# A change to a kernel

A Trainium2 kernel in Tile for eight cores. Each change is traced through the code before it is run; then its result is given, and at the end why.

## The inputs

From the reference program:

~~~python
kernel_name = 'mk_adaln_d1_jaxref_r8_be4a76'
~~~

The reference program's inputs, by name, type and shape, before any split over the cores:

~~~text
L0_attn_x: bfloat16 [32, 256, 128]
L0_attn_Wg: bfloat16 [128, 128]
L0_attn_bg: bfloat16 [128]
L0_attn_Wv: bfloat16 [128, 128]
L0_attn_bv: bfloat16 [128]
L0_attn_Wd: bfloat16 [128, 128]
L0_attn_bd: bfloat16 [128]
L0_ffn_gate_w: bfloat16 [8, 128]
L0_ffn_gate_b: bfloat16 [8]
L0_ffn_w1: bfloat16 [8, 128, 512]
L0_ffn_b1: bfloat16 [8, 512]
L0_ffn_w2: bfloat16 [8, 512, 128]
L0_ffn_b2: bfloat16 [8, 128]
L0_c: bfloat16 [32, 128]
L0_wmod: bfloat16 [128, 768]
~~~

## The kernel

This version passes the check below.

~~~python
from concourse import mybir
from concourse.libnrt import (PhysicalAddress, get_dma_mask_from_physical,
                              logical_to_physical_core_id)
F32 = mybir.dt.float32
BF = mybir.dt.bfloat16
ALU = mybir.AluOpType
ACT = mybir.ActivationFunctionType
GROUPS = [list(range(8))]
NB = 4
K = 3
def input_shard_spec():
    ax = ("core_a", "core_b", "hbm")
    return {"L0_attn_x": (ax, None, None), "L0_c": (ax, None)}
ORDER = (
    (58, 0), (109, 0), (65, 0), (88, 0), (95, 0), (69, 0), (71, 0), (77, 0), (90, 0), (89, 0), (59, 0), (1,
    0), (0, 0), (8, 0), (3, 0), (111, 0), (2, 0), (105, 0), (9, 0), (64, 0), (103, 0), (4, 0), (84, 0), (11,
    0), (68, 0), (10, 0), (5, 0), (94, 0), (62, 0), (12, 0), (14, 0), (7, 0), (13, 0), (86, 0), (6, 0), (17,
    0), (22, 0), (25, 0), (106, 0), (15, 0), (30, 0), (23, 0), (18, 0), (16, 0), (82, 0), (24, 0), (19, 0),
    (31, 1), (28, 0), (27, 0), (20, 0), (134, 0), (21, 0), (32, 0), (26, 0), (29, 0), (136, 0), (133, 0), (33,
    0), (35, 0), (34, 0), (135, 0), (37, 0), (290, 0), (39, 0), (44, 0), (36, 0), (112, 0), (38, 0), (81, 0),
    (291, 1), (184, 0), (40, 0), (137, 0), (107, 0), (72, 0), (41, 0), (185, 1), (114, 0), (80, 0), (138, 0),
    (76, 0), (100, 0), (96, 0), (85, 0), (92, 0), (42, 0), (43, 0), (45, 0), (139, 0), (75, 0), (46, 0), (61,
    0), (140, 1), (141, 0), (48, 0), (47, 0), (142, 0), (116, 0), (50, 0), (131, 0), (49, 0), (97, 0), (87,
    0), (143, 1), (51, 0), (115, 0), (187, 0), (52, 0), (132, 1), (145, 0), (53, 0), (146, 0), (63, 0), (91,
    0), (83, 0), (108, 0), (55, 0), (149, 1), (110, 0), (78, 0), (99, 0), (60, 0), (101, 0), (67, 0), (54, 0),
    (151, 0), (189, 0), (186, 0), (144, 0), (56, 0), (237, 0), (188, 0), (152, 0), (104, 0), (57, 1), (238,
    0), (190, 0), (239, 0), (147, 0), (292, 0), (241, 0), (296, 0), (150, 0), (148, 0), (294, 0), (293, 0),
    (316, 0), (318, 0), (191, 0), (320, 0), (297, 0), (153, 0), (298, 0), (299, 0), (117, 0), (74, 0), (73,
    0), (66, 0), (295, 0), (118, 0), (154, 0), (317, 0), (119, 0), (155, 0), (156, 0), (321, 1), (121, 0),
    (319, 0), (157, 0), (322, 0), (300, 0), (158, 0), (323, 0), (301, 0), (159, 0), (120, 0), (304, 0), (160,
    0), (165, 0), (161, 0), (306, 0), (122, 0), (124, 0), (310, 0), (162, 0), (308, 0), (123, 0), (70, 0),
    (113, 0), (163, 0), (79, 0), (125, 0), (309, 0), (93, 0), (102, 0), (98, 0), (126, 0), (324, 0), (302, 0),
    (311, 0), (325, 0), (164, 0), (307, 0), (127, 0), (167, 1), (166, 0), (128, 0), (192, 0), (240, 0), (305,
    0), (193, 0), (168, 0), (326, 1), (129, 0), (312, 0), (194, 0), (169, 0), (313, 0), (130, 0), (242, 0),
    (328, 0), (243, 0), (314, 0), (332, 0), (244, 0), (329, 0), (330, 0), (333, 1), (334, 0), (303, 0), (331,
    0), (170, 0), (342, 0), (171, 0), (348, 0), (335, 0), (172, 0), (346, 0), (315, 0), (173, 0), (349, 1),
    (344, 0), (174, 0), (195, 0), (343, 0), (336, 0), (177, 0), (196, 0), (327, 0), (338, 0), (347, 0), (245,
    0), (339, 0), (175, 0), (337, 0), (176, 0), (246, 0), (345, 0), (197, 0), (178, 0), (198, 0), (199, 0),
    (247, 0), (340, 0), (370, 0), (200, 0), (374, 0), (202, 1), (371, 1), (372, 0), (201, 0), (356, 0), (375,
    0), (358, 0), (373, 1), (350, 0), (204, 0), (352, 0), (357, 0), (203, 0), (353, 0), (205, 0), (362, 0),
    (179, 0), (359, 0), (206, 0), (376, 0), (180, 0), (351, 0), (363, 0), (181, 1), (248, 0), (360, 0), (207,
    0), (208, 0), (377, 0), (209, 0), (249, 0), (210, 0), (251, 0), (361, 0), (211, 0), (252, 0), (378, 0),
    (213, 0), (212, 0), (255, 1), (381, 0), (214, 0), (380, 0), (218, 0), (215, 0), (250, 0), (354, 0), (257,
    0), (384, 0), (216, 0), (386, 0), (253, 0), (388, 0), (385, 0), (387, 1), (390, 0), (254, 0), (379, 0),
    (258, 0), (389, 0), (182, 0), (217, 0), (364, 0), (220, 1), (219, 0), (366, 0), (183, 0), (382, 0), (367,
    0), (391, 0), (341, 0), (365, 0), (256, 0), (221, 0), (368, 1), (392, 0), (222, 0), (394, 0), (259, 0),
    (420, 0), (355, 0), (393, 0), (421, 0), (261, 0), (406, 0), (260, 0), (408, 0), (407, 0), (412, 0), (409,
    1), (223, 0), (369, 0), (410, 0), (413, 0), (262, 0), (224, 0), (263, 0), (422, 0), (411, 0), (265, 0),
    (426, 0), (225, 0), (264, 0), (395, 0), (427, 0), (383, 0), (266, 0), (414, 0), (267, 0), (268, 0), (226,
    0), (415, 0), (271, 0), (396, 0), (424, 0), (227, 0), (423, 0), (434, 0), (269, 0), (425, 1), (440, 0),
    (436, 0), (441, 0), (438, 0), (230, 0), (270, 0), (228, 0), (416, 0), (273, 0), (229, 0), (439, 0), (428,
    0), (231, 0), (429, 0), (272, 0), (232, 0), (431, 0), (435, 0), (397, 0), (233, 0), (274, 0), (417, 0),
    (234, 0), (275, 0), (437, 0), (235, 0), (418, 0), (484, 0), (236, 0), (456, 0), (398, 1), (485, 0), (458,
    0), (457, 1), (460, 0), (459, 0), (462, 0), (399, 1), (470, 0), (461, 1), (472, 0), (471, 0), (488, 0),
    (400, 0), (419, 0), (473, 1), (276, 0), (401, 0), (474, 0), (489, 0), (430, 0), (277, 0), (442, 0), (463,
    0), (279, 0), (443, 0), (278, 0), (432, 0), (444, 0), (280, 0), (445, 0), (475, 0), (283, 0), (281, 0),
    (512, 0), (402, 0), (433, 0), (518, 0), (446, 1), (513, 1), (404, 0), (516, 0), (476, 0), (514, 0), (282,
    0), (403, 0), (519, 1), (490, 0), (517, 0), (447, 0), (464, 0), (465, 0), (284, 0), (477, 0), (405, 0),
    (467, 0), (285, 0), (466, 0), (515, 0), (286, 0), (478, 0), (468, 0), (448, 1), (481, 0), (287, 0), (491,
    0), (479, 0), (288, 0), (449, 1), (480, 0), (289, 0), (486, 0), (482, 0), (498, 0), (487, 0), (450, 0),
    (504, 0), (469, 0), (451, 0), (502, 0), (499, 1), (505, 0), (500, 0), (492, 0), (503, 1), (495, 0), (501,
    0), (494, 0), (483, 0), (493, 0), (506, 0), (452, 0), (496, 0), (507, 0), (509, 0), (454, 0), (508, 0),
    (497, 0), (539, 0), (545, 0), (453, 0), (510, 0), (543, 0), (541, 0), (520, 0), (544, 0), (522, 0), (540,
    1), (455, 0), (542, 0), (521, 0), (546, 1), (511, 0), (523, 0), (553, 0), (557, 0), (524, 0), (555, 0),
    (559, 0), (558, 0), (547, 0), (548, 0), (556, 1), (560, 0), (525, 0), (567, 0), (554, 0), (569, 0), (568,
    1), (570, 0), (573, 0), (561, 0), (550, 0), (574, 0), (562, 0), (549, 0), (571, 0), (537, 0), (526, 1),
    (572, 0), (564, 0), (563, 0), (527, 1), (538, 0), (575, 0), (576, 0), (552, 0), (551, 0), (530, 0), (528,
    0), (577, 0), (566, 1), (578, 0), (531, 0), (532, 0), (565, 0), (580, 1), (529, 0), (533, 0), (579, 0),
    (581, 0), (582, 0), (583, 0), (534, 0), (535, 0), (584, 0), (536, 0), (586, 0), (585, 0), (587, 0),
)
class Planner:
    OUT = {"PE": 200, "ACT": 190, "DVE": 180, "Pool": 110, "SP": 650, "DMA": 300, "LINK": 110}
    def __init__(self):
        self.ops, self.tags, self.ext = [], {}, {}
        self.due, self.step, self.after = 0, 1, 0
    def tag(self, name, bufs):
        self.tags[name] = bufs
    def ready(self, key, t):
        self.ext[key] = t
    def phase(self, due, step=1, after=0):
        self.due, self.step, self.after = due, step, after
    def op(self, options, reads=(), writes=(), alloc=()):
        self.ops.append(dict(opt=options, r=list(reads), w=list(writes), al=list(alloc),
                             p=self.due, nb=self.after, i=len(self.ops)))
        self.due += self.step
    def plan(self):
        ops = self.ops
        last_w, readers, users = {}, {}, {}
        slot_seq = {t: [] for t in self.tags}
        for o in ops:
            o["deps"] = set()
            for k in o["r"]:
                if k in last_w:
                    o["deps"].add(last_w[k])
            for k in o["w"]:
                if k in last_w:
                    o["deps"].add(last_w[k])
                o["deps"].update(readers.get(k, ()))
            for k in o["r"]:
                readers.setdefault(k, []).append(o["i"])
            for k in o["w"]:
                last_w[k], readers[k] = o["i"], []
            o["deps"].discard(o["i"])
            for k in set(o["r"]) | set(o["w"]):
                users.setdefault(k, set()).add(o["i"])
        end, eng_of, free, order, todo = {}, {}, {}, [], list(ops)
        def slot_ready(o):
            t = 0
            for tag, key in o["al"]:
                seq = slot_seq[tag]
                n = len(seq) - self.tags[tag]
                if n >= 0:
                    for u in users[seq[n]]:
                        if u not in end:
                            return None
                        t = max(t, end[u] + 100)
            return t
        while todo:
            cands = []
            for o in todo:
                if any(d not in end for d in o["deps"]):
                    continue
                s = slot_ready(o)
                if s is None:
                    continue
                base = max([s, o["nb"]] + [self.ext.get(k, 0) for k in o["r"]])
                pick = None
                for (e, d, fn) in o["opt"]:
                    d0 = d
                    rd = base
                    for q in o["deps"]:
                        lat = self.OUT[eng_of[q]]
                        if eng_of[q] == e and e in ("PE", "SP"):
                            lat = 0
                        rd = max(rd, end[q] + lat)
                    st = max(rd, free.get(e, 0))
                    if e == "PE":
                        d = d * (0.833 if st < 15500 else 0.53) + 10 + (60 if rd > free.get(e, 0) else 0)
                    if pick is None or st + d < pick[0]:
                        pick = (st + d, st, e, (o["i"], o["opt"].index((e, d0, fn))))
                cands.append((pick[1], o["p"], o, pick))
            assert cands, "planner stuck: " + str([(o["w"], o["al"]) for o in todo[:8]])
            best = None
            for e in {c[3][2] for c in cands}:
                mine = [c for c in cands if c[3][2] == e]
                t0 = min(c[0] for c in mine)
                c = min((c for c in mine if c[0] <= t0 + 40), key=lambda c: c[1])
                if best is None or (c[0], c[1]) < (best[0], best[1]):
                    best = c
            st, _, o, (en, _, e, fn) = best
            end[o["i"]], eng_of[o["i"]], free[e] = en, e, en
            for tag, key in o["al"]:
                slot_seq[tag].append(key)
            order.append((st, len(order), fn, e, en, o["w"]))
            todo.remove(o)
        order.sort(key=lambda q: (q[0], q[1]))
        self.order = order
        return [q[2] for q in order]
def kernel(tc, ins, outs):
    nc = tc.nc
    with (
        tc.sbuf_pool(name="const", bufs=1) as cp,
        tc.sbuf_pool(name="hid", bufs=1) as hp,
        tc.sbuf_pool(name="prod", bufs=1) as pp,
        tc.psum_pool(name="ps", bufs=6) as pf,
        tc.psum_pool(name="ps_y", bufs=2) as py,
    ):
        every = cp.tile([128, 2, 8, 256], BF, name="every")
        near = [cp.tile([128, 3, 256], BF, name=f"near{i}") for i in range(2)]
        far = [cp.tile([128, 4, 256], BF, name=f"far{i}") for i in range(2)]
        mine = cp.tile([128, NB, 256], BF, name="mine")
        for t in near + far:
            nc.vector.memset(t[:], 0.0)
        with tc.collective(replica_groups=GROUPS, shared_outs=[every[:]] + [t[:] for t in near + far], sems=6) as cc:
            body(tc, nc, ins, outs[0], cp, hp, pp, py, pf, every, near, far, mine, cc)
def body(tc, nc, ins, out, cp, hp, pp, py, pf, every, near, far, mine, cc):
    P = Planner()
    P.tag("ps", 6)
    P.tag("y", 2)
    T = {}
    def sb(key, shape, dt=F32):
        T[key] = cp.tile(shape, dt, name=key)
        return T[key]
    def fe_tile(key, shape, dt=F32):
        T[key] = pf.tile(shape, dt, name=key, tag="ps")
        return T[key]
    V, G, A, PE = nc.vector, nc.gpsimd, nc.scalar, nc.tensor
    x = ins["L0_attn_x"]
    xr = x.rearrange("b (p j) d -> p b j d", j=2)
    xall = sb("xall", [128, NB, 2, 128], BF)
    crow = sb("crow", [4, 128], BF)
    rowa = sb("rowa", [3, 128], BF)
    rowb = sb("rowb", [40, 128], BF)
    wmod = sb("wmod", [128, 768], BF)
    W = sb("W", [128, 3, 128], BF)
    w1 = sb("w1", [128, 8, 512], BF)
    w2 = sb("w2", [128, 32, 128], BF)
    b2 = sb("b2", [16, 2, 128], BF)
    gbias = sb("gbias", [1, 8], BF)
    ident = sb("ident", [128, 128], BF)
    zero = sb("zero", [128, 128], BF)
    ones = sb("ones", [1, 128], BF)
    mhalf = sb("mhalf", [128, 2])
    dummy = sb("dummy", [1, 2])
    w1d = ins["L0_ffn_w1"].rearrange("e d h -> d e h")
    w2d = ins["L0_ffn_w2"].rearrange("e (c h) o -> h (e c) o", h=128)
    with tc.manual_schedule():
        V.memset(dummy[:], 0.0)
        V.memset(ident[:], 0.0)
        V.memset(zero[:], 0.0)
        V.memset(ones[:], 1.0)
        V.memset(mhalf[:], -0.5)
        V.memset(b2[:], 0.0)
        A.dma_start(out=crow[:], in_=ins["L0_c"][:, :])
        A.activation(dummy[:, 1:2], dummy[:, 0:1], ACT.Tanh)
        G.affine_select(out=ident[:], in_=ident[:], compare_op=ALU.not_equal, fill=1.0, base=0,
                        pattern=[[-1, 128]], channel_multiplier=1)
        sp = nc.sync
        sp.dma_start(out=xall[:, 0], in_=xr[:, 0])
        sp.dma_start(out=wmod[:], in_=ins["L0_wmod"][:, :])
        for i, nm in enumerate(("d", "v", "g")):
            sp.dma_start(out=W[:, i, :], in_=ins[f"L0_attn_W{nm}"][:, :])
        for i, nm in enumerate(("d", "v", "g")):
            sp.dma_start(out=rowa[i:i + 1, :], in_=ins[f"L0_attn_b{nm}"].rearrange("(o d) -> o d", o=1))
        sp.dma_start(out=xall[:, 1], in_=xr[:, 1])
        sp.dma_start(out=rowb[0:32, :], in_=ins["L0_ffn_b1"].rearrange("e (c h) -> (e c) h", h=128))
        sp.dma_start(out=rowb[32:40, :], in_=ins["L0_ffn_gate_w"][:, :])
        sp.dma_start(out=gbias[:], in_=ins["L0_ffn_gate_b"].rearrange("(o e) -> o e", o=1))
        for j in range(2):
            sp.dma_start(out=b2[8 * j:8 * j + 8, j, :], in_=ins["L0_ffn_b2"][:, :])
        for q in range(4):
            sp.dma_start(out=w1[:, 2 * q:2 * q + 2, :], in_=w1d[:, 2 * q:2 * q + 2, :])
            sp.dma_start(out=w2[:, 8 * q:8 * q + 8, :], in_=w2d[:, 8 * q:8 * q + 8, :])
            if q == 0:
                sp.dma_start(out=xall[:, 2:4], in_=xr[:, 2:4])
        for k, t in dict(x0=2300, c=2660, wmod=3400, W0=3600, W1=3950, W2=4350, rowa=5200, x1=5700,
                         rowb=6500, gbias=6700, b2=7100, x2_in=10000, x3=10000).items():
            P.ready(k, t)
        P.ready("zero", 900)
        for e in range(8):
            P.ready(f"w1_{e}", (8200, 10800, 13000, 15200)[e // 2])
            P.ready(f"w2_{e}", (9700, 12300, 14500, 16700)[e // 2])
        def stats(src, skey, nm, extra_nmr):
            st, mv = sb(f"st{nm}", [128, 2, 6]), sb(f"mv{nm}", [128, 2, 2])
            rs, ve, nmr = sb(f"rs{nm}", [128, 2]), sb(f"ve{nm}", [128, 2]), sb(f"nmr{nm}", [128, 2])
            for j in range(2):
                P.op([("DVE", 202, lambda j=j: V.bn_stats(st[:, j, :], src()[:, j, :]))],
                     [skey[j]] + [k for k in ("x2x0",) if nm == "b0"], [f"st{nm}{j}"])
            for j in range(2):
                P.op([("DVE", 75, lambda j=j: V.bn_aggr(mv[:, j, :], st[:, j, :]))], [f"st{nm}{j}"], [f"mv{nm}{j}"])
            P.op([("DVE", 71, lambda: V.tensor_scalar(ve[:], mv[:, :, 1], 1e-5, None, ALU.add))],
                 [f"mv{nm}0", f"mv{nm}1"], [f"ve{nm}"])
            P.op([("Pool", 664, lambda: G.tensor_tensor(rs[:], ve[:], mhalf[:], ALU.pow))], [f"ve{nm}"], [f"rs{nm}"])
            if extra_nmr:
                P.op([("DVE", 75, lambda: V.scalar_tensor_tensor(nmr[:], mv[:, :, 0], -1.0, rs[:], ALU.mult, ALU.mult))],
                     [f"rs{nm}", f"mv{nm}0", f"mv{nm}1"], [f"nmr{nm}"])
            return mv, rs, nmr
        def normalize(src, skey, dst, dkey, nm, mv, rs, nmr, fast, dve_ns):
            for j in range(2):
                if fast:
                    P.op([("DVE", dve_ns, lambda j=j: V.tensor_scalar(
                        dst[:, j, :], src()[:, j, :], mv[:, j, 0:1], rs[:, j:j + 1], ALU.subtract, ALU.mult))],
                        [skey, f"rs{nm}", f"mv{nm}{j}"], [f"{dkey}{j}"])
                else:
                    P.op([("Pool", 420, lambda j=j: G.tensor_scalar(
                        dst[:, j, :], src()[:, j, :], rs[:, j:j + 1], nmr[:, j:j + 1], ALU.mult, ALU.add)),
                          ("DVE", dve_ns, lambda j=j: V.tensor_scalar(
                        dst[:, j, :], src()[:, j, :], rs[:, j:j + 1], nmr[:, j:j + 1], ALU.mult, ALU.add))],
                        [skey, f"nmr{nm}"], [f"{dkey}{j}"])
        def ln1(b):
            xn = sb(f"xn{b}", [128, 2, 128], BF)
            xk = {0: "x0", 1: "x1", 2: "x2_in", 3: "x3"}[b]
            src = lambda: xall[:, b]
            mv, rs, nmr = stats(src, [xk, xk], f"a{b}", b > 0)
            normalize(src, xk, xn, f"xn{b}_", f"a{b}", mv, rs, nmr, b == 0, 223)
        def setup_mod():
            cTf = {}
            th, sl = sb("th", [128, 4]), sb("sl", [128, 4])
            shl = sb("shl", [128, 2, 4], BF)
            ctb = sb("ctb", [128, 4])
            def ct():
                t = fe_tile("cT", [128, 4], BF)
                PE.transpose(t[:], crow[:], ident[0:4, 0:4])
            P.op([("PE", 30, ct)], ["c"], ["cT"], [("ps", "cT")])
            P.op([("ACT", 100, lambda: A.activation(th[:], T["cT"][:], ACT.Tanh, scale=0.5))], ["cT"], ["th"])
            P.op([("DVE", 75, lambda: V.scalar_tensor_tensor(shl[:, 0], th[:], 1.0, T["cT"][:], ALU.add, ALU.mult))],
                 ["th", "cT"], ["shi"])
            P.op([("DVE", 75, lambda: V.scalar_tensor_tensor(sl[:], th[:], 1.0, T["cT"][:], ALU.add, ALU.mult))],
                 ["th", "cT"], ["sl"])
            P.op([("DVE", 73, lambda: V.tensor_tensor(shl[:, 1], sl[:], shl[:, 0], ALU.subtract))],
                 ["sl", "shi"], ["slo"])
            def mm(ks, key):
                t = fe_tile(key, [128, len(ks), 4])
                for n, k in enumerate(ks):
                    for i in range(2):
                        PE.matmul(t[:, n, :], lhsT=wmod[:, k * 128:(k + 1) * 128], rhs=shl[:, i],
                                  start=(i == 0), stop=(i == 1))
            P.op([("PE", 140, lambda: mm((1, 0), "modA"))], ["shi", "slo", "wmod"], ["modA"], [("ps", "modA")])
            P.op([("PE", 260, lambda: mm((4, 3, 2, 5), "modB"))], ["shi", "slo", "wmod"], ["modB"], [("ps", "modB")])
            sc1, sh1 = sb("sc1", [128, 4]), sb("sh1", [128, 4])
            sc2, sh2 = sb("sc2", [128, 4]), sb("sh2", [128, 4])
            P.op([("DVE", 71, lambda: V.tensor_scalar(sc1[:], T["modA"][:, 0, :], 0.5, 1.0, ALU.mult, ALU.add))],
                 ["modA"], ["sc1"])
            P.op([("DVE", 71, lambda: V.tensor_scalar(sh1[:], T["modA"][:, 1, :], 0.5, None, ALU.mult))],
                 ["modA"], ["sh1"])
        def warm(n):
            for i in range(n):
                def mm(i=i):
                    if i == 0:
                        T["warm"] = py.tile([128, 4, 128], F32, name="warm", tag="y")
                    PE.matmul(T["warm"][:, 0, :], lhsT=zero[:], rhs=zero[:], start=True, stop=True)
                t = 1800 + i * 110 if i < 30 else 5100 + (i - 30) * 270
                P.phase(t, 0, t)
                P.op([("PE", 128, mm)], ["zero"] + (["warm0"] if i else []), [f"warm{i}"], [("y", "warm0")] if i == 0 else [])
        def setup_w():
            wT = sb("wT", [128, 3, 128], BF)
            def tr():
                t = fe_tile("wTp", [128, 3, 128], BF)
                for i in range(3):
                    PE.transpose(t[:, i, :], W[:, i, :], ident[:])
            P.op([("PE", 384, tr)], ["W0", "W1", "W2"], ["wTp"], [("ps", "wTp")])
            P.op([("ACT", 371, lambda: A.copy(wT[:], T["wTp"][:]))], ["wTp"], ["wT"])
            bh = sb("bh", [128, 3])
            bvc = sb("bvc", [128, 1])
            def tb():
                t = fe_tile("rT", [128, 4], BF)
                PE.transpose(t[:, 0:3], rowa[:], ident[0:3, 0:3])
            P.op([("PE", 128, tb)], ["rowa"], ["rT"], [("ps", "rT")])
            P.op([("DVE", 70, lambda: V.tensor_scalar(bh[:], T["rT"][:, 0:3], 0.5, None, ALU.mult))], ["rT"], ["bh"])
            P.op([("DVE", 70, lambda: V.tensor_copy(bvc[:], T["rT"][:, 1:2]))], ["rT"], ["bvc"])
        def setup_mod2():
            sc2, sh2 = T["sc2"], T["sh2"]
            ta, tb = sb("ta", [128, 2, 4]), sb("tb", [128, 2, 4])
            hgab, hgl = sb("hgab", [128, 2, 4]), sb("hgl", [128, 2, 4], BF)
            mB = lambda: T["modB"][:, 2:4, :]
            P.op([("DVE", 73, lambda: V.tensor_scalar(tb[:], mB(), 0.0, 0.5, ALU.is_ge, ALU.subtract))], ["modB"], ["tb"])
            P.op([("DVE", 73, lambda: V.tensor_tensor(ta[:], tb[:], mB(), ALU.mult))], ["modB", "tb"], ["ta"])
            P.op([("DVE", 73, lambda: V.scalar_tensor_tensor(hgab[:], ta[:], 0.25, tb[:], ALU.max, ALU.mult))],
                 ["ta", "tb"], ["hgab"])
            P.op([("DVE", 71, lambda: V.tensor_scalar(sc2[:], T["modB"][:, 0, :], 0.5, 1.0, ALU.mult, ALU.add))],
                 ["modB"], ["sc2"])
            P.op([("DVE", 71, lambda: V.tensor_scalar(sh2[:], T["modB"][:, 1, :], 0.5, None, ALU.mult))],
                 ["modB"], ["sh2"])
            sga = sb("sga", [128, 4])
            P.op([("DVE", 71, lambda: V.tensor_scalar(sga[:], hgab[:, 0], -0.5, None, ALU.mult))], ["hgab"], ["sga"])
            P.op([("DVE", 71, lambda: V.tensor_copy(hgl[:, 0], hgab[:, 1]))], ["hgab"], ["hgl0"])
            P.op([("DVE", 71, lambda: V.tensor_tensor(hgl[:, 1], hgab[:, 1], hgl[:, 0], ALU.subtract))],
                 ["hgab", "hgl0"], ["hgl"])
        def setup_late():
            b1c, gwT = sb("b1c", [128, 32]), sb("gwT", [128, 8], BF)
            def tr():
                t = fe_tile("rbT", [128, 40], BF)
                PE.transpose(t[:], rowb[:], ident[0:40, 0:40])
            P.op([("PE", 128, tr)], ["rowb"], ["rbT"], [("ps", "rbT")])
            P.op([("DVE", 98, lambda: V.tensor_copy(b1c[:], T["rbT"][:, 0:32]))], ["rbT"], ["b1c"])
            P.op([("DVE", 70, lambda: V.tensor_copy(gwT[:], T["rbT"][:, 32:40]))], ["rbT"], ["gwT"])
        h2 = sb("h2", [128, NB * 2, 128], BF)
        g = sb("g", [128, NB * 2, 8])
        acc = sb("acc", [128, NB * 2, 128])
        x2 = sb("x2", [128, NB * 2, 128])
        gbB = sb("gbB", [128, NB, 128])
        def fe(b):
            cs = slice(2 * b, 2 * b + 2)
            sc1, sh1, sc2, sh2 = (T[k] for k in ("sc1", "sh1", "sc2", "sh2"))
            wT, bh, bvc, sga = T["wT"], T["bh"], T["bvc"], T["sga"]
            h1 = sb(f"h1{b}", [128, 2, 128], BF)
            tha, av = (sb(f"{n}{b}", [128, 256]) for n in ("tha", "av"))
            vb = sb(f"vb{b}", [128, 2, 128])
            uu, ss = (sb(f"{n}{b}", [128, 256]) for n in ("uu", "ss"))
            thg, sgg = (sb(f"{n}{b}", [128, 2, 128]) for n in ("thg", "sgg"))
            yy, xn2 = (sb(f"{n}{b}", [128, 2, 128], BF) for n in ("yy", "xn2"))
            xn = T[f"xn{b}"]
            tim = lambda ap: ap.rearrange("d (p j) -> d p j", j=2)
            chk = lambda ap: ap.rearrange("d j p -> d p j")
            def tr():
                t = fe_tile(f"xT{b}", [128, 2, 128], BF)
                for j in range(2):
                    PE.transpose(t[:, j, :], xn[:, j, :], ident[:])
            P.op([("PE", 256, tr)], [f"xn{b}_0", f"xn{b}_1"], [f"xT{b}"], [("ps", f"xT{b}")])
            P.op([("DVE", 319, lambda: V.tensor_scalar(h1[:], T[f"xT{b}"][:], sc1[:, b:b + 1], sh1[:, b:b + 1],
                                                       ALU.mult, ALU.add)),
                  ("ACT", 452, lambda: A.activation(h1[:], T[f"xT{b}"][:], ACT.Identity, bias=sh1[:, b:b + 1],
                                                    scale=sc1[:, b:b + 1]))],
                 [f"xT{b}", "sc1", "sh1"], [f"h1{b}"])
            def mmz(i, key, n, k):
                if k == 0:
                    fe_tile(key, [128, n, 2, 128])
                PE.matmul(T[key][:, k], lhsT=wT[:, i, :], rhs=h1[:], start=True, stop=True)
            if b == 0:
                zs = [(f"z{q}{b}", f"z{q}{b}", 1, 0) for q in "dvg"]
            else:
                zs = [(f"zd{b}", f"zd{b}", 1, 0), (f"zvg{b}", f"zvg{b}", 2, 0), (f"zvg{b}", f"zvg{b}b", 2, 1)]
            for i, (tk, key, n, k) in enumerate(zs):
                P.op([("PE", 256, lambda i=i, tk=tk, n=n, k=k: mmz(i, tk, n, k))],
                     [f"h1{b}", "wT"] + ([tk] if k else []), [key], [("ps", tk)] if k == 0 else [])
            zv = lambda: T[zs[1][0]][:, zs[1][3]]
            zg = lambda: T[zs[2][0]][:, zs[2][3]]
            kv, kg = zs[1][1], zs[2][1]
            vdep = [kv, kg] if b else [kv]
            P.op([("ACT", 358, lambda: A.activation(tim(tha[:]), chk(T[f"zd{b}"][:, 0]), ACT.Tanh, bias=bh[:, 0:1], scale=0.5))],
                 [f"zd{b}", "bh"], [f"tha{b}"])
            P.op([("Pool", 363, lambda: G.tensor_scalar(av[:], tha[:], 0.5, 0.5, ALU.mult, ALU.add))],
                 [f"tha{b}"], [f"av{b}"])
            vbo = [("DVE", 335, lambda: V.tensor_scalar(vb[:], zv(), bvc[:], None, ALU.add))]
            if b:
                vbo.append(("ACT", 358, lambda: A.activation(vb[:], zv(), ACT.Identity, bias=bvc[:])))
            P.op(vbo, vdep + ["bvc"], [f"vb{b}"])
            P.op([("DVE", 335, lambda: V.scalar_tensor_tensor(tim(uu[:]), tim(tha[:]), 1.0, chk(vb[:]),
                                                              ALU.subtract, ALU.mult))],
                 [f"vb{b}", f"tha{b}"], [f"uu{b}"])
            P.op([("ACT", 358, lambda: A.activation(thg[:], zg(), ACT.Tanh, bias=bh[:, 2:3], scale=0.5))],
                 [kg, "bh"] + ([f"vb{b}", kv] if b else []), [f"thg{b}"])
            P.op([("Pool", 527, lambda: G.tensor_scalar(sgg[:], thg[:], sga[:, b:b + 1], sga[:, b:b + 1], ALU.mult, ALU.add))],
                 [f"thg{b}", "sga"], [f"sgg{b}"])
            P.op([("DVE", 582, lambda: V.tensor_tensor_scan(ss[:], av[:], uu[:], 0.0, ALU.mult, ALU.add))],
                 [f"av{b}", f"uu{b}"], [f"ss{b}"])
            for j in range(2):
                P.op([("DVE", 202, lambda j=j: V.tensor_tensor(yy[:, j, :], sgg[:, j, :], tim(ss[:])[:, :, j], ALU.mult))],
                     [f"sgg{b}", f"ss{b}"], [f"yy{b}{j}"])
            def mx():
                PE.matmul(T[f"x2p{b}"][:], lhsT=ident[:], rhs=xall[:, b], start=True, stop=False)
            def my(j):
                PE.matmul(T[f"x2p{b}"][:, j, :], lhsT=yy[:, j, :], rhs=ident[:], start=False, stop=(j == 1))
            def mx2(j):
                if j == 0:
                    fe_tile(f"x2p{b}", [128, 2, 128])
                if b and j == 0:
                    mx()
                my(j)
            def mxx():
                fe_tile(f"x2p{b}", [128, 2, 128])
                mx()
            if b == 0:
                P.op([("PE", 256, mxx)], ["x0", "zg0"], ["x2x0"], [("ps", "x2x0")])
                for j in range(2):
                    P.op([("PE", 128, lambda j=j: my(j))], [f"yy{b}{j}", "x2x0"] + ([f"x2p{b}0"] if j else []), [f"x2p{b}{j}"])
            else:
                for j in range(2):
                    P.op([("PE", 128 if j else 384, lambda j=j: mx2(j))], [f"yy{b}{j}"] + ([f"x2p{b}0"] if j else []),
                         [f"x2p{b}{j}"], [("ps", f"x2p{b}0")] if j == 0 else [])
            src = lambda: T[f"x2p{b}"]
            mv, rs, nmr = stats(src, [f"x2p{b}1", f"x2p{b}1"], f"b{b}", b > 0)
            P.op([("ACT", 264, lambda: A.copy(x2[:, cs, :], T[f"x2p{b}"][:]))], [f"x2p{b}0", f"x2p{b}1", f"stb{b}0", f"stb{b}1"] + (["x2x0"] if b == 0 else []), [f"x2{b}"])
            if b == 0:
                normalize(src, "x2x0", xn2, f"xn2{b}_", f"b{b}", mv, rs, nmr, True, 319)
            else:
                normalize(lambda: x2[:, cs, :], f"x2{b}", xn2, f"xn2{b}_", f"b{b}", mv, rs, nmr, False, 256)
            def tr2():
                t = fe_tile(f"x2T{b}", [128, 2, 128], BF)
                for j in range(2):
                    PE.transpose(t[:, j, :], xn2[:, j, :], ident[:])
            P.op([("PE", 256, tr2)], [f"xn2{b}_0", f"xn2{b}_1"], [f"x2T{b}"], [("ps", f"x2T{b}")])
            P.op([("DVE", 319, lambda: V.tensor_scalar(h2[:, cs, :], T[f"x2T{b}"][:], sc2[:, b:b + 1], sh2[:, b:b + 1],
                                                       ALU.mult, ALU.add)),
                  ("ACT", 452, lambda: A.activation(h2[:, cs, :], T[f"x2T{b}"][:], ACT.Identity, bias=sh2[:, b:b + 1],
                                                    scale=sc2[:, b:b + 1]))],
                 [f"x2T{b}", "sc2", "sh2"], [f"h2{b}"])
        def gates(b):
            cs = slice(2 * b, 2 * b + 2)
            gwT = T["gwT"]
            mx, dl, mk, ex, em = (sb(f"{n}{b}", [128, 2, 8]) for n in ("mx", "dl", "mk", "ex", "em"))
            sm, ri = sb(f"sm{b}", [128, 2]), sb(f"ri{b}", [128, 2])
            def mm():
                t = fe_tile(f"lg{b}", [128, 2, 8])
                for j in range(2):
                    PE.matmul(t[:, j, :], lhsT=h2[:, 2 * b + j, :], rhs=gwT[:], start=True, stop=False)
                    PE.matmul(t[:, j, :], lhsT=ones[:], rhs=gbias[:], start=False, stop=True)
            P.op([("PE", 300, mm)], [f"h2{b}", "gwT", "gbias"], [f"lg{b}"], [("ps", f"lg{b}")])
            lg = lambda: T[f"lg{b}"]
            P.op([("DVE", 146, lambda: [V.max(mx[:, j, :], lg()[:, j, :]) for j in range(2)])], [f"lg{b}"], [f"mx{b}"])
            P.op([("DVE", 85, lambda: V.tensor_tensor(dl[:], lg()[:], mx[:, :, 0:1].to_broadcast([128, 2, 8]), ALU.subtract))],
                 [f"lg{b}", f"mx{b}"], [f"dl{b}"])
            P.op([("DVE", 85, lambda: V.tensor_tensor(mk[:], lg()[:], mx[:, :, 1:2].to_broadcast([128, 2, 8]), ALU.is_ge))],
                 [f"lg{b}", f"mx{b}"], [f"mk{b}"])
            P.op([("ACT", 107, lambda: A.activation(ex[:], dl[:], ACT.Exp))], [f"dl{b}"], [f"ex{b}"])
            P.op([("DVE", 85, lambda: V.tensor_reduce(sm[:], ex[:], mybir.AxisListType.X, ALU.add))], [f"ex{b}"], [f"sm{b}"])
            P.op([("DVE", 81, lambda: V.reciprocal(ri[:], sm[:]))], [f"sm{b}"], [f"ri{b}"])
            P.op([("Pool", 176, lambda: G.tensor_tensor(em[:], ex[:], mk[:], ALU.mult))], [f"ex{b}", f"mk{b}"], [f"em{b}"])
            P.op([("DVE", 85, lambda: V.scalar_tensor_tensor(
                g[:, cs, :], em[:], 2.0, ri[:].unsqueeze(2).to_broadcast([128, 2, 8]), ALU.mult, ALU.mult))],
                [f"em{b}", f"ri{b}"], [f"g{b}"])
        def gb_rows(b):
            hgl = T["hgl"]
            def mm():
                t = fe_tile(f"gbp{b}", [128, 128])
                for k in range(2):
                    PE.matmul(t[:], lhsT=hgl[:, k, b:b + 1].to_broadcast([128, 128]), rhs=ident[:],
                              start=(k == 0), stop=(k == 1))
            P.op([("PE", 256, mm)], ["hgl"], [f"gbp{b}"], [("ps", f"gbp{b}")])
            P.op([("DVE", 198, lambda: V.tensor_copy(gbB[:, b, :], T[f"gbp{b}"][:])),
                  ("ACT", 200, lambda: A.copy(gbB[:, b, :], T[f"gbp{b}"][:]))], [f"gbp{b}"], [f"gbB{b}"])
        def b2_term(b):
            cs = slice(2 * b, 2 * b + 2)
            gbf, gT = sb(f"gbf{b}", [128, 2, 8], BF), sb(f"gT{b}", [16, 128], BF)
            P.op([("DVE", 77, lambda: V.tensor_copy(gbf[:], g[:, cs, :]))], [f"g{b}"], [f"gbf{b}"])
            def tr():
                t = fe_tile(f"gTp{b}", [16, 128], BF)
                PE.transpose(t[:], gbf[:].rearrange("p j e -> p (j e)"), ident[:])
            P.op([("PE", 128, tr)], [f"gbf{b}"], [f"gTp{b}"], [("ps", f"gTp{b}")])
            P.op([("ACT", 158, lambda: A.copy(gT[:], T[f"gTp{b}"][:])),
                  ("DVE", 198, lambda: V.tensor_copy(gT[:], T[f"gTp{b}"][:]))], [f"gTp{b}"], [f"gT{b}"])
            def mm():
                t = fe_tile(f"b2p{b}", [128, 2, 128])
                for j in range(2):
                    PE.matmul(t[:, j, :], lhsT=gT[:], rhs=b2[:, j, :], start=True, stop=True)
            P.op([("PE", 256, mm)], [f"gT{b}", "b2"], [f"b2p{b}"], [("ps", f"b2p{b}")])
            P.op([("ACT", 264, lambda: A.copy(acc[:, cs, :], T[f"b2p{b}"][:])),
                  ("DVE", 335, lambda: V.tensor_copy(acc[:, cs, :], T[f"b2p{b}"][:]))], [f"b2p{b}"], [f"acc{b}"])
        def expert(e, b0, nb, mode="acc"):
            n = nb * 256
            cs = slice(2 * b0, 2 * (b0 + nb))
            bs = range(b0, b0 + nb)
            u = f"{b0}_{e}"
            b1c = T["b1c"]
            for c in range(4):
                k = e * 4 + c
                def l1(c=c):
                    if c == 0:
                        T[f"hid{u}"] = hp.tile([128, 4, n], BF, name=f"hid{u}")
                    t = T[f"zp{u}_{c}"] = pf.tile([128, 512], F32, name=f"zp{u}_{c}", tag="ps")
                    PE.matmul(t[:, 0:n], lhsT=w1[:, e, c * 128:(c + 1) * 128],
                              rhs=h2[:, cs, :].rearrange("d j p -> d (j p)"), start=True, stop=True)
                al = [("ps", f"zp{u}_{c}")]
                P.op([("PE", n, l1)], [f"h2{b}" for b in bs] + [f"w1_{e}"] + ([f"hid{u}"] if c else []),
                     [f"zp{u}_{c}"] + ([f"hid{u}"] if c == 0 else []), al)
                P.op([("ACT", 571 if nb == 2 else 358, lambda c=c, k=k: A.activation(
                    T[f"hid{u}"][:, c, 0:n], T[f"zp{u}_{c}"][:, 0:n], ACT.Relu, bias=b1c[:, k:k + 1])),
                    ("DVE", 658 if nb == 2 else 392, lambda c=c, k=k: V.tensor_scalar(
                        T[f"hid{u}"][:, c, 0:n], T[f"zp{u}_{c}"][:, 0:n], b1c[:, k:k + 1], 0.0, ALU.add, ALU.max))],
                    [f"zp{u}_{c}", "b1c", f"hid{u}"], [f"hid{u}_{c}"])
            for j in range(2 * nb):
                def l2(j=j):
                    if j == 0:
                        T[f"yp{u}"] = py.tile([128, 4, 128], F32, name=f"yp{u}", tag="y")
                    for c in range(4):
                        PE.matmul(T[f"yp{u}"][:, j, :], lhsT=T[f"hid{u}"][:, c, j * 128:(j + 1) * 128],
                                  rhs=w2[:, 4 * e + c, :], start=(c == 0), stop=(c == 3))
                P.op([("PE", 512, l2)], [f"hid{u}_{c}" for c in range(4)] + [f"w2_{e}", f"hid{u}"] + ([f"yp{u}"] if j else []),
                     [f"yp{u}" if j == 0 else f"yp{u}_{j}"], [("y", f"yp{u}")] if j == 0 else [])
            ykeys = [f"yp{u}"] + [f"yp{u}_{j}" for j in range(1, 2 * nb)]
            if mode == "acc":
                def mulg():
                    t = T[f"pr{u}"] = pp.tile([128, 2 * nb, 128], F32, name=f"pr{u}")
                    V.tensor_tensor(t[:, 0:2 * nb], T[f"yp{u}"][:, 0:2 * nb],
                                    g[:, cs, e:e + 1].to_broadcast([128, 2 * nb, 128]), ALU.mult)
                def mulga():
                    t = T[f"pr{u}"] = pp.tile([128, 2 * nb, 128], F32, name=f"pr{u}")
                    for j in range(2 * nb):
                        A.activation(t[:, j, :], T[f"yp{u}"][:, j, :], ACT.Copy, scale=g[:, 2 * b0 + j, e:e + 1])
                P.op([("DVE", 602 if nb == 2 else 335, mulg), ("ACT", 505 * nb, mulga)], ykeys + [f"g{b}" for b in bs], [f"pr{u}"])
                P.op([("Pool", 1217 if nb == 2 else 679, lambda: G.tensor_tensor(
                    acc[:, cs, :], acc[:, cs, :], T[f"pr{u}"][:, 0:2 * nb], ALU.add))],
                    [f"pr{u}"] + [f"acc{b}" for b in bs], [f"acc{b}" for b in bs])
            else:
                b = b0
                for j in range(2):
                    P.op([("DVE", 260, lambda j=j: V.scalar_tensor_tensor(
                        T[f"tl{u}"][:, j, :], T[f"yp{u}"][:, j, :], g[:, 2 * b + j, e:e + 1], gbB[:, b, :],
                        ALU.mult, ALU.mult))],
                        [ykeys[j], ykeys[0], f"g{b}", f"gbB{b}"], [f"tl{u}{j}"])
        od = out.rearrange("(r b) (p j) d -> b p r j d", r=8, j=2)
        def p2p(b):
            sems = cc.sems[b:b + 2] if b == 2 else cc.sems[b + 1:b + 3]
            n, f = near[b - 2], far[b - 2]
            for arm in tc.SwitchCoreId([mybir.EngineType.Pool], n=128):
                rank = arm.logical % 8
                phys = [logical_to_physical_core_id(arm.logical - rank + r, arm.node_id_4, trn_type="TRN2")
                        for r in range(8)]
                if rank:
                    pa = PhysicalAddress.from_phys(phys[0], node_id=arm.node_id_4)
                    cc.remote_dma(n[:, rank - 1, :] if rank < 4 else f[:, rank - 4, :], mine[:, b, :],
                                  remote_sem=sems[rank // 4], pid=pa.pnc, routing_id=pa.rid,
                                  dma_engine_mask=get_dma_mask_from_physical(phys[rank], phys[0]))
                else:
                    cc.wait_entry_barrier(synchronizes=[n[:], f[:]])
                    for sem, lo, hi, t in ((sems[0], 1, 4, n), (sems[1], 4, 8, f)):
                        cc.wait_inc(sem, sum(bin(get_dma_mask_from_physical(phys[r], phys[0])).count("1")
                                             for r in range(lo, hi)), acquire=[t[:]])
        def out_part(b, q, eng):
            r0, r1 = ((1, 4), (4, 8))[q]
            t = (near, far)[q][b - 2]
            eng.dma_start(out=od[b][:, r0:r1].rearrange("p r j d -> p r (j d)"), in_=t[:])
        def own_part(b, eng):
            eng.dma_start(out=od[b][:, 0].rearrange("p j d -> p (j d)"), in_=mine[:, b, :])
        def send(b):
            if b == 2:
                P.op([("SP", 400, lambda: own_part(b, nc.sync))], [f"mine{b}"], [f"outo{b}"])
                P.op([("DMA", 200, None)], [f"outo{b}"], [f"outp{b}"])
                P.op([("Pool", 350, lambda: p2p(b))], [f"mine{b}"], [f"tx{b}"])
                P.op([("DMA", 300, None)], [f"tx{b}"], [f"in{b}0"])
                P.op([("LINK", 1600, None)], [f"tx{b}"], [f"in{b}1"])
                for q in range(2):
                    P.op([("SP", 400, lambda q=q: out_part(b, q, nc.sync))], [f"in{b}{q}"], [f"outi{b}{q}"])
                    P.op([("DMA", (600, 800)[q], None)], [f"outi{b}{q}"], [f"out{b}{q}"])
                return
            def tx():
                cc.remote_dma_broadcast_einops(every[:, b], mine[:, b, :], remote_sem=cc.sems[b],
                                               repeat="R p f -> S p R f")
                cc.wait_inc(cc.sems[b], 16, acquire=[every[:, b]])
            P.op([("Pool", 100, tx)], [f"mine{b}"], [f"tx{b}"])
            P.op([("DMA", 1500, None)], [f"tx{b}"], [f"every{b}"])
            for q in range(2):
                P.op([("SP", 400, lambda q=q: nc.sync.dma_start(
                    out=od[b][:, 4 * q:4 * q + 4].rearrange("p r j d -> p r (j d)"),
                    in_=every[:, b, 4 * q:4 * q + 4, :]))], [f"every{b}"], [f"outi{b}{q}"])
                P.op([("DMA", 800, None)], [f"outi{b}{q}"], [f"out{b}{q}"])
        def send_last():
            b = NB - 1
            own_part(b, nc.scalar)
            p2p(b)
            out_part(b, 0, nc.sync)
            out_part(b, 1, nc.scalar)
        def finish(b):
            cs = slice(2 * b, 2 * b + 2)
            t = sb(f"fin{b}", [128, 2, 128])
            P.op([("DVE", 335, lambda: V.tensor_tensor(t[:], acc[:, cs, :], gbB[:, b, :].unsqueeze(1).to_broadcast([128, 2, 128]), ALU.mult)),
                  ("Pool", 679, lambda: G.tensor_tensor(t[:], acc[:, cs, :], gbB[:, b, :].unsqueeze(1).to_broadcast([128, 2, 128]), ALU.mult))],
                 [f"acc{b}", f"gbB{b}"], [f"fin{b}"])
            m = lambda: mine[:, b, :].rearrange("p (j o) -> p j o", j=2)
            P.op([("DVE", 335, lambda: V.tensor_tensor(m(), t[:], x2[:, cs, :], ALU.add)),
                  ("Pool", 679, lambda: G.tensor_tensor(m(), t[:], x2[:, cs, :], ALU.add))],
                 [f"fin{b}", f"x2{b}"], [f"mine{b}"])
            send(b)
        def finish_last(b, early, late):
            cs = slice(2 * b, 2 * b + 2)
            for e in early:
                P.phase(P.due + 1000, 0)
                expert(e, b, 1)
            t, base = sb(f"fin{b}", [128, 2, 128]), sb(f"base{b}", [128, 2, 128])
            P.op([("DVE", 335, lambda: V.tensor_tensor(t[:], acc[:, cs, :], gbB[:, b, :].unsqueeze(1).to_broadcast([128, 2, 128]), ALU.mult))],
                 [f"acc{b}", f"gbB{b}"], [f"fin{b}"])
            P.op([("DVE", 335, lambda: V.tensor_tensor(base[:], t[:], x2[:, cs, :], ALU.add))],
                 [f"fin{b}", f"x2{b}"], [f"base{b}0", f"base{b}1"])
            for i, e in enumerate(late):
                u = f"{b}_{e}"
                sb(f"tl{u}", [128, 2, 128])
                P.phase(P.due + 1000, 0)
                expert(e, b, 1, mode="late")
                fin = i == len(late) - 1
                for j in range(2):
                    def add(j=j, u=u, fin=fin):
                        dst = mine[:, b, j * 128:(j + 1) * 128] if fin else base[:, j, :]
                        V.tensor_tensor(dst, T[f"tl{u}"][:, j, :], base[:, j, :], ALU.add)
                    def addp(j=j, u=u, fin=fin):
                        dst = mine[:, b, j * 128:(j + 1) * 128] if fin else base[:, j, :]
                        G.tensor_tensor(dst, T[f"tl{u}"][:, j, :], base[:, j, :], ALU.add)
                    P.op([("DVE", 202, add), ("Pool", 410, addp)], [f"tl{u}{j}", f"base{b}{j}"],
                         [f"mine{b}" if j == 0 else f"mine{b}_1"] if fin else [f"base{b}{j}"])
        t0 = 14000
        one, two = 1250, 2250
        need = [t0, t0 + K * one]
        need.append(need[1] + (8 - K) * two)
        need.append(need[2] + K * two)
        P.phase(0)
        ln1(0)
        setup_mod()
        setup_w()
        setup_mod2()
        fe(0)
        warm(56)
        P.phase(7000)
        setup_late()
        for b in range(NB):
            n = need[b]
            if b:
                P.phase(n - 11500, 100, n - 16000)
                ln1(b)
                P.phase(n - 10000, 400, n - 14000)
                fe(b)
            P.phase(n + 500, 100)
            gates(b)
            P.phase(n + 2500, 100)
            b2_term(b)
            P.phase(8500 + 100 * b, 0, 5500)
            gb_rows(b)
        t = t0
        for e in range(K):
            P.phase(t, 0)
            expert(e, 0, 1)
            t += one
        for e in range(K, 8):
            P.phase(t, 0)
            expert(e, 0, 2)
            t += two
        P.phase(t + 3000)
        finish(0)
        for e in range(K):
            P.phase(t, 0)
            expert(e, 1, 2)
            t += two
        P.phase(t + 3000)
        finish(1)
        for e in range(K, 8):
            P.phase(t, 0)
            expert(e, 2, 2)
            t += two
        P.phase(t)
        finish(2)
        P.phase(t, 50)
        finish_last(3, range(K - 3), range(K - 3, K))
        P.op([("Pool", 250, None)], ["mine3", "mine3_1", "tx0", "tx1", "tx2"], ["txl"])
        P.op([("DMA", 300, None)], ["txl"], ["in30"])
        P.op([("LINK", 1600, None)], ["txl"], ["in31"])
        P.op([("SP", 400, None)], ["in30"], ["outi30"])
        P.op([("DMA", 600, None)], ["outi30"], ["out30"])
        P.op([("SP", 400, None)], ["in31"], ["outi31"])
        P.op([("DMA", 800, None)], ["outi31", "out30", "outp2"] + [f"out{b}{q}" for b in range(3) for q in range(2)], ["end"])
        for i, k in ORDER or P.plan():
            fn = P.ops[i]["opt"][k][2]
            if fn is not None:
                fn()
    send_last()
~~~

## The check

Each version is built for the chip and then run in the instruction-level simulator with its race detector on. The run must end, and the outputs must be finite and agree with the reference within bounds. A version can fail by a data race, a semaphore race, a deadlock, NaN or inf, wrong values, a read of memory that it has not written, or a refusal by the build. The simulator fills memory that was never written with NaN and refuses most reads of bytes that still belong to an earlier tile. Tile gives a tile its slot at its first write; tiles of one tag take their slots in the order in which the code first writes them, while other ready work may be reordered; a deadlock over slots is found when the kernel is built. The race detector takes semaphore waits and drains, with what follows from them, as order. Queue order serves between TensorE's matmuls and transposes, except in the row-tile case below; on another engine it does not order a compute instruction's write after an earlier compute instruction's read, whatever the distance. It also counts as data races, when nothing orders them, two engines on one PSUM bank and 32-partition quadrant, reads included; two matmuls from different row tiles of one tiling mode into one bank and quadrant; and two Pool instructions in which different Q7 cores both read or both write the same 16 partitions, the cores being counted from each operand's start partition. A wait on an engine's compute instruction covers its earlier compute instructions. Most reads of SBUF or PSUM bytes last written under another tensor's name are refused, padding included.

## Change 1, to the kernel above

~~~diff
--- before.py
+++ after.py
@@ -169,8 +169,6 @@
         near = [cp.tile([128, 3, 256], BF, name=f"near{i}") for i in range(2)]
         far = [cp.tile([128, 4, 256], BF, name=f"far{i}") for i in range(2)]
         mine = cp.tile([128, NB, 256], BF, name="mine")
-        for t in near + far:
-            nc.vector.memset(t[:], 0.0)
         with tc.collective(replica_groups=GROUPS, shared_outs=[every[:]] + [t[:] for t in near + far], sems=6) as cc:
             body(tc, nc, ins, outs[0], cp, hp, pp, py, pf, every, near, far, mine, cc)
 def body(tc, nc, ins, out, cp, hp, pp, py, pf, every, near, far, mine, cc):
@@ -215,6 +213,8 @@
         A.activation(dummy[:, 1:2], dummy[:, 0:1], ACT.Tanh)
         G.affine_select(out=ident[:], in_=ident[:], compare_op=ALU.not_equal, fill=1.0, base=0,
                         pattern=[[-1, 128]], channel_multiplier=1)
+        for t in near + far:
+            G.memset(t[:].bitcast(F32) if hasattr(t[:], "bitcast") else t[:], 0.0)
         sp = nc.sync
         sp.dma_start(out=xall[:, 0], in_=xr[:, 0])
         sp.dma_start(out=wmod[:], in_=ins["L0_wmod"][:, :])
~~~

### Trace

1. The diff, hunk by hunk.
 - Hunk 1 removes `for t in near + far: nc.vector.memset(t[:], 0.0)`, which stood before `tc.collective(...)`. It touched four tiles: near0 and near1 [128,3,256] BF, far0 and far1 [128,4,256] BF.
 - Hunk 2 adds, inside `tc.manual_schedule()` after the `affine_select` on ident and before the sync loads, four memsets on `G` (Pool), each through an fp32 bitcast if the AP has one. No semaphore, tag, PSUM bank or size changes.

2. Are the bytes covered? near has 3*256*2 = 1536 bytes per partition, viewed as fp32 [128,3,128]: 3*128*4 = 1536. far has 2048 bytes, viewed as [128,4,128]. The last dimension, 256, is even, so every bf16 pair makes one whole word. Zero has the same bits in both dtypes, so the later bf16 reads see 0.0. If `bitcast` were absent, the `hasattr` branch falls back to the bf16 form. Coverage is complete under the same tile names.

3. Is the operand legal on Pool? The tiles come from `cp`, an SBUF pool. The Trainium skill bars GpSimd only from PSUM and lists memset among its operations. For fp32 the start must be a multiple of 4. SBUF tiles are padded to 32-byte units, so the bitcast start is aligned. The operand is legal.

4. Who reads near and far first? `out_part(2, 0)` does `eng.dma_start(... in_=t[:])` on every rank. On ranks 1 to 7 nothing arrives in their own near0, so the memset is what makes it finite. It still precedes every read in program order, and Tile tracks the Pool write to the SP and ACT reads. Ranks 1 to 7 send out zeros, as before.

5. Is naming a tile in `shared_outs` before its first write a fault? Before, near and far were written first; now they are not. `every[:]` stands in the same list and has no write before the collective; its first writer is the broadcast inside. The four tiles are now in that position. How the builder treats a local engine write to a shared output inside the collective is not printed.

6. Can a peer's remote write land on rank 0 before rank 0's memset? The old memset ended before collective entry; the new one comes after it, so an entry signal alone might not cover it. Trace block 2 on rank 1: `cc.remote_dma(n[:, 0, :], mine[:, 2, :], ...)` in `p2p(2)`. Its `send(2)` comes after `send(0)` and `send(1)`, whose `tx` runs `remote_dma_broadcast_einops(every[:, b], ...)` and then `cc.wait_inc(cc.sems[b], 16, acquire=[every[:, b]])`. The full 16 needs the share of all eight senders, rank 0 included.

7. Is rank 0's broadcast after its memset? It sends `mine[:, 0, :]`, which needs x2, acc and gbB; acc comes from `G.tensor_tensor` accumulations and the gates use Pool's `em`. These are Pool instructions far behind the memsets, and other engines wait on them: `g` on DVE reads `em`, `pr` reads `g`. A wait on an engine's compute instruction covers its earlier compute instructions, so the memsets are complete before mine[0] exists. The chain is: rank 0's memset, a later Pool op, DVE, mine[0], the broadcast, rank 1's sems[0] at 16, then rank 1's p2p(2). In ORDER the tx ops are 386 region entries ahead of the last blocks' work, and `p2p(3)` in `send_last` is last of all. That `wait_inc` holds the Pool stream is inferred from its placement beside the Pool sends.

8. Correction to step 7: the "386 region" figure is not derived from the op numbering and is dropped. The order rests on the data: the `expert` loops for blocks 0 and 1 are declared and timed before `finish(2)`, and p2p(2) needs mine[2].

9. On rank 0 itself: `cc.wait_entry_barrier(synchronizes=[n[:], f[:]])` and `wait_inc(..., acquire=[t[:]])` name the same tiles on Pool, so local tracking sees the memset as an earlier write. The semaphore counts for sems[2:4] and sems[4:6] are untouched.

10. Neighbours on Pool: `affine_select` touches ident, the memsets touch four distinct tiles, and all start at partition 0, so each Q7 core keeps its own 16 partitions. The removed DVE memsets carried no wait that later code needs: dummy, ident, zero and ones are written separately. The memsets only delay Pool's first `pow`.

11. Weighing: the riskiest access is the new Pool write to near0 against a peer's remote write. It is closed by `cc.wait_inc(cc.sems[b], 16, ...)` on the earlier broadcasts. What remains open is whether the collective accepts or orders a local write made after entry. The forecast is a pass, with a data race as the main alternative.

Verdict before the run: it passes the check (chance of passing: 69 in 100).

### Result

The version failed with a data race.

~~~text
concourse.bass_interp.WorkerRaceCondition: Worker process crashed during simulation: 1 (exit code 1)
Worker 1 raised bass_rust.RaceCondition: Multi-core race on near0_110: prior op issued by core 0, current op issued by core 2 (detected on core 0)
WRITE(near0_110) without proper synchronization with prior op WRITE(near0_110) which is core 0 Pool instruction #7, but this WRITE is only synchronized with core 0 Pool instructions through #4.
Prior Instruction I-146 :  PL Memset wait:S[DMAHOSTGEN0_88]>=16 out=[dt.float32@near0_110_set:[[384, 128], [1, 384]]] mode=Const constant=0  layer=timed_kernel
Current Instruction I-1315 :  PL RemoteDMAHostgenTriggerAnt wait:S[monotonic_255]>=R[Pool_monotonic_255_cnt] out=[dt.bfloat16@near0_110_set+256:[[768, 128], [1, 256]]] in=[dt.bfloat16@mine_114_set+512:[[1024, 128], [1, 256]]] local_sem_update=SyncUpdate(sync_type='semaphore', id=122, ant_name='DMAHOSTGEN3_88', update_mode='sem-add-imm', update_value=16, update_reg=None) dma_engine_masks=[65535] alu_ops=[0] n_srcs=[1] n_dsts=[1] dst_core_ids=[4] dst_routing_ids=[0] dst_write_sems=[103] dst_write_sem_names=['collective_2_88'] src_core_ids=[256] src_read_sems=[256] src_read_sem_names=['']  layer= [cut]
Prior Instruction Traceback:
File "kernel.py", line 173, in kernel
body(tc, nc, ins, outs[0], cp, hp, pp, py, pf, every, near, far, mine, cc)
File "kernel.py", line 217, in body
G.memset(t[:].bitcast(F32) if hasattr(t[:], "bitcast") else t[:], 0.0)
Current Instruction Traceback:
File "kernel.py", line 173, in kernel
body(tc, nc, ins, outs[0], cp, hp, pp, py, pf, every, near, far, mine, cc)
File "kernel.py", line 711, in body
fn()
~~~

## Trying a fix

The current WRITE is core 2's `cc.remote_dma` in `p2p(2)`: near0 at +256 is `n[:, rank - 1, :]` for rank 2, the source `mine` at +512 is block 2, and collective_2 is `sems[0]`. The prior WRITE is core 0's `G.memset`, Pool #7, while the sender is ordered only behind core 0's Pool #4. The added loop stands inside `tc.collective`, so core 0's entry signal no longer covers the zeroing. Steps 6 and 7 closed this gap with `cc.wait_inc(cc.sems[b], 16, ...)`, but that call only declares a count: it holds later accesses to `every[:, b]`, not core 2's send from `mine`. The other three tiles have the same slip. The zeroing must precede entry for all four. Pool can still do it there, in fp32 words; blocking waits would hold later sends as well.

~~~diff
--- before.py
+++ after.py
@@ -170,4 +170,6 @@
         far = [cp.tile([128, 4, 256], BF, name=f"far{i}") for i in range(2)]
         mine = cp.tile([128, NB, 256], BF, name="mine")
+        for t in near + far:
+            nc.gpsimd.memset(t[:].bitcast(F32) if hasattr(t[:], "bitcast") else t[:], 0.0)
         with tc.collective(replica_groups=GROUPS, shared_outs=[every[:]] + [t[:] for t in near + far], sems=6) as cc:
             body(tc, nc, ins, outs[0], cp, hp, pp, py, pf, every, near, far, mine, cc)
@@ -214,6 +216,4 @@
         G.affine_select(out=ident[:], in_=ident[:], compare_op=ALU.not_equal, fill=1.0, base=0,
                         pattern=[[-1, 128]], channel_multiplier=1)
-        for t in near + far:
-            G.memset(t[:].bitcast(F32) if hasattr(t[:], "bitcast") else t[:], 0.0)
         sp = nc.sync
         sp.dma_start(out=xall[:, 0], in_=xr[:, 0])
~~~

The four memsets now come before `tc.collective`, where the passing kernel had its DVE ones, so the entry signal over `shared_outs` should wait for them and every peer's write to near or far follows. They stay on Pool in fp32 words, a form that already built and ran. No count or space changes. The risk is that the signal, likely issued from Pool as well, gets no wait on a Pool write; the tracked dependency makes that unlikely. Chance of passing: 91 in 100.

The patched version passed the check.

The pass confirms that Pool may zero all four tiles in fp32 words ahead of `tc.collective`, and that the order the forecast hoped for is there; the patched version was not run on a chip. It cures the fault and keeps Pool and the word form. It gives up the memsets' place behind `affine_select`: they now stand ahead of collective entry again. The run does not show which instruction carries the order, and no other place needs mending. Zeroing before entry is one way to get the order, not the only one that the rule allows: with the memsets left inside, an executed wait for an earlier broadcast from core 0, such as `cc.wait_inc` with `block_collective=True`, could order a peer's send too. That form was not run.

## Why change 1 failed

The deciding rule comes from the message: a peer's remote write must be ordered after the owner's earlier write to the same bytes.

Before change 1, `nc.vector.memset(t[:], 0.0)` stood ahead of `tc.collective(...)`, so a core entered the collective only after zeroing its tiles, and the peers' sends followed that entry.

On a chip only the checker objects, as far as the printed lines show: the memset is among core 0's first Pool work, and the peer's send follows its whole computation of `mine[:, 2]`. No chip was run.

The trace in hindsight. Step 6 asked the right question, and step 7 closed it falsely: "rank 0's memset, a later Pool op, DVE, mine[0], the broadcast, rank 1's sems[0] at 16, then rank 1's p2p(2)". The last link does not exist. That `wait_inc` "holds the Pool stream" was called an inference and then used as the closing line in step 11. The call names only `every[:, b]` and has no `block_collective=True`.

Step 8 dropped the 386 figure but kept the conclusion, resting it on planner times and on `mine[2]`, which is the sender's own data and says nothing about core 0.

Step 10 said the removed memsets carried no wait that later code needs. Their place before `tc.collective` was what ordered the peers behind them, and the patched version passes with that place restored. Step 9 considered only local tracking on rank 0.

To carry over. When the initialisation of a shared output moves from before `tc.collective` to inside it, look for an executed order from that write to each peer's send; a plain `cc.wait_inc` on a buffer that the send does not use gives none by itself.
